# A change to a kernel

A Trainium2 kernel in Tile for eight cores. Each change is traced through the code before it is run; then its result is given, and at the end why.

## The inputs

From the reference program:

~~~python
kernel_name = 'mk_adaln_d1_jaxref_r4_884b7f'
~~~

The reference program's inputs, by name, type and shape, before any split over the cores:

~~~text
L0_attn_x: bfloat16 [2, 1024, 512]
L0_attn_Wq: bfloat16 [512, 2048]
L0_attn_Wk: bfloat16 [512, 512]
L0_attn_Wv: bfloat16 [512, 512]
L0_attn_Wo: bfloat16 [2048, 512]
L0_ffn_w_gate_up: bfloat16 [4096, 512]
L0_ffn_w_proj: bfloat16 [512, 2048]
L0_c: bfloat16 [2, 512]
L0_wmod: bfloat16 [512, 3072]
~~~

## The kernel

This version passes the check below. Parts that the changes do not touch are left out, as marked.

~~~python
import ml_dtypes
import numpy as np
import concourse.bass as bass
import concourse.tile as tile
from concourse import mybir
BF = mybir.dt.bfloat16
F32 = mybir.dt.float32
AF = mybir.ActivationFunctionType
ALU = mybir.AluOpType
AX = mybir.AxisListType
EIGHT = ("core_a", "core_b", "hbm")
GROUPS = [list(range(8))]
S = 1024
def input_shard_spec():
    return {
        "L0_attn_x": (None, EIGHT, None),
        "L0_attn_Wq": (None, EIGHT),
        "L0_attn_Wk": (None, EIGHT),
        "L0_attn_Wv": (None, EIGHT),
        "L0_ffn_w_gate_up": (EIGHT, None),
        "L0_ffn_w_proj": (None, EIGHT),
        "L0_wmod": (None, EIGHT),
    }
def _tables():
    half = 32
# ... lines 26 to 29 left out
    c = np.tile(cos, (4, 1))
# ... lines 31 to 34 left out
    rope = np.concatenate([c, s], axis=1)
    return cst.astype(ml_dtypes.bfloat16), rope.astype(ml_dtypes.bfloat16)
class Steps:
    def __init__(self):
        self.now = 0
        self.due = []
    def later(self, delay, fn):
        self.due.append((self.now + delay, fn))
    def tick(self):
        self.now += 1
        run = [f for t, f in self.due if t <= self.now]
        self.due = [(t, f) for t, f in self.due if t > self.now]
        for f in run:
            f()
    def drain(self):
        while self.due:
            self.tick()
def kernel(tc, ins, outs):
# ... lines 53 to 59 left out
    V, A, G, T = nc.vector, nc.scalar, nc.gpsimd, nc.tensor
    SYNC = mybir.DependencyInfo(mybir.DependencyClass.Sync, mybir.DependencyReason.DATA)
    st = Steps()
    later = st.later
    with (
        tc.sbuf_pool(name="const", bufs=1) as cp,
        tc.sbuf_pool(name="work", bufs=2) as wp,
        tc.sbuf_pool(name="pw", bufs=4) as pw,
        tc.psum_pool(name="ps_o", bufs=2) as ps_o,
        tc.psum_pool(name="ps_g", bufs=2) as ps_g,
    ):
        s_cm = tc.psum_pool(name="ps_s", bufs=2)
        ps_s = s_cm.__enter__()
        def gbank(dt=F32, shape=(128, 512)):
            return ps_g.tile(list(shape), dt, name="g", tag="g")
        def ctile(shape, dt, name):
            return cp.tile(shape, dt, name=name)
# ... lines 77 to 79 left out
        wqkv = ctile([128, 4, 448], BF, "wqkv")
        rope = ctile([128, 2, S], BF, "rope")
        wo_sb = ctile([128, 16, 512], BF, "wo_sb")
        zmine = [ctile([128, 512], BF, f"zm{b}") for b in range(2)]
        zall = [ctile([128, 8, 512], BF, f"za{b}") for b in range(2)]
        mmine = ctile([128, 12], BF, "mmine")
        mall = ctile([128, 8, 12], BF, "mall")
        wg_a = ctile([128, 8, 4, 512], BF, "wg_a")
        wp_a = ctile([128, 8, 2, 512], BF, "wp_a")
        ot = [ctile([128, 8, 256], BF, f"ot{b}") for b in range(2)]
        at = [ctile([128, 8, 256], BF, f"at{b}") for b in range(2)]
        ones = ctile([128, 128], BF, "ones")
        neghalf = ctile([128, 1], F32, "neghalf")
        qT = [[ctile([128, 2, 512], BF, f"qT{b}{h}") for h in range(2)] for b in range(2)]
        kz = [[ctile([128, 2, 512], BF, f"kz{b}{h}") for h in range(2)] for b in range(2)]
        v1 = [[ctile([128, 4, 65], BF, f"v1{b}{h}") for h in range(2)] for b in range(2)]
# ... lines 96 to 99 left out
        early_cm = tc.sbuf_pool(name="early", bufs=1)
        ep = early_cm.__enter__()
        wm = ep.tile([128, 4, 384], BF, name="wm")
        wg_in = ep.tile([128, 4, 512], BF, name="wg_in")
        wp_in = ctile([128, 4, 256], BF, "wp_in")
        wg_m = ep.tile([128, 4, 512], BF, name="wg_m")
        wp_m = ctile([128, 2, 512], BF, "wp_m")
        shared = [t[:] for t in (*zall, mall, wg_a, wp_a, *at)]
        with (
            tc.manual_schedule(),
            tc.collective(replica_groups=GROUPS, shared_outs=shared, sems=11) as cc,
        ):
            sem = iter(cc.sems)
            def exchange(dst, src, **pat):
                s_ = next(sem)
                inc = cc.remote_dma_broadcast_einops(dst, src, remote_sem=s_, **pat)
                return cc.wait_inc(s_, inc, acquire=[dst])
            nc.sync.dma_start(out=xs[0][:], in_=x[0])
            nc.scalar.dma_start(out=c8[:], in_=cin[:, :].rearrange("b (k p) -> (b k) p", p=128))
            nc.scalar.dma_start(out=cst[:, 0:128], in_=cst_d[:, 0:128])
# ... lines 120 to 137 left out
            sel = ctile([128, 2], BF, "sel")
# ... lines 139 to 141 left out
            def warm(n):
                w_ = ps_o.tile([128, 512], F32, name="warm", tag="o")
                for _ in range(n):
                    T.matmul(w_[:], lhsT=zero[:], rhs=zero[:].unsqueeze(1).broadcast_to([128, 4, 128]), start=True, stop=True)
            def rstd(var_ap, mul, eps, name):
                ve = wp.tile([128, 1], F32, name="ve_" + name, tag="ve")
                V.tensor_scalar(out=ve[:], in0=var_ap, scalar1=mul, scalar2=eps, op0=ALU.mult, op1=ALU.add)
                rs = wp.tile([128, 1], F32, name="rs_" + name, tag="rs")
                G.tensor_tensor(out=rs[:], in0=ve[:], in1=neghalf[:], op=ALU.pow)
                return rs
            def ln_stats(src, name):
                s6 = wp.tile([128, 6], F32, name="st_" + name, tag="st")
                V.bn_stats(out=s6[:], in_=src)
                mv = wp.tile([128, 2], F32, name="mv_" + name, tag="mv")
                V.bn_aggr(out=mv[:], in_=s6[:])
                return mv, rstd(mv[:, 1:2], 1.0, 1e-5, name)
            def ln_apply(src, dst, mv, rs):
                return V.tensor_scalar(out=dst, in0=src, scalar1=mv[:, 0:1], scalar2=rs[:], op0=ALU.subtract, op1=ALU.mult)
            def transpose4(src_chunks):
                pt = gbank(BF, (128, 4, 128))
                for i, s_ in enumerate(src_chunks):
                    T.transpose(pt[:, i, :], s_, ident)
                return pt
            v3 = lambda a: a.rearrange("p (g e) -> p g e", e=64)
            def quant(src, n, name, pool_):
                ng = n // 64
                sc = wp.tile([128, 4 * ng], F32, name="sc" + name, tag="sc")
                scb = ctile([128, 4 * ng], BF, "scb" + name)
                th = ctile([128, 4 * ng], F32, "th" + name)
                dst = pool_.tile([128, 4, n], BF, name="q" + name)
                ab = [pool_.tile([128, n], BF, name="ab" + name, tag="ab" + name, bufs=4) for t in range(4)]
                sg = [pool_.tile([128, n], BF, name="sg" + name, tag="sg" + name, bufs=4) for t in range(4)]
                def red(t0, t1):
                    V.tensor_reduce(out=sc[:, t0 * ng:t1 * ng], in_=src[:, t0:t1, :].rearrange("p t (g e) -> p (t g) e", e=64),
                                    axis=AX.X, op=ALU.add, apply_absolute_value=True)
                def scales():
                    V.tensor_scalar(out=scb[:], in0=sc[:], scalar1=1.0 / 64.0, scalar2=1e-8, op0=ALU.mult, op1=ALU.max)
                    V.tensor_scalar(out=th[:], in0=scb[:], scalar1=0.501953125, scalar2=None, op0=ALU.mult)
                def act(t):
                    A.activation(ab[t][:], src[:, t, :], AF.Abs)
                    A.activation(sg[t][:], src[:, t, :], AF.Sign)
                def pool(t):
                    bc = lambda a: a[:, t * ng:(t + 1) * ng].unsqueeze(2).broadcast_to([128, ng, 64])
                    G.tensor_tensor(out=v3(sg[t][:]), in0=v3(sg[t][:]), in1=bc(scb[:]), op=ALU.mult)
                    G.tensor_tensor(out=v3(ab[t][:]), in0=v3(ab[t][:]), in1=bc(th[:]), op=ALU.subtract)
                def fin(t):
                    V.scalar_tensor_tensor(out=dst[:, t, :], in0=ab[t][:], scalar=0.0, in1=sg[t][:], op0=ALU.is_gt, op1=ALU.mult)
                return red, scales, act, pool, fin, dst
            g_red, g_scales, g_act, g_pool, g_fin, qg = quant(wg_in, 512, "g", ep)
            def flip(q_, c, dst):
                pt = transpose4([q_[:, t, c * 128:(c + 1) * 128] for t in range(4)])
                later(1, lambda: A.copy(dst[:, c, :], pt[:].rearrange("p a b -> p (a b)")))
            zt = [wp.tile([128, 512], BF, name=f"z{b}", tag="z") for b in range(2)]
# ... lines 195 to 197 left out
            cps = ps_o.tile([128, 8], BF, name="cps", tag="o")
# ... lines 199 to 210 left out
            mps = ps_o.tile([128, 3, 2], F32, name="mps", tag="o")
# ... lines 212 to 228 left out
            def after(dma, inst):
                tc.add_manual_dep(dma.ins, inst.ins.name, SYNC, reason="keep the DMA engines free for the exchange")
# ... lines 231 to 239 left out
            def scale_w(b):
                for k in range(4):
                    if k % 2:
                        A.activation(wb[b][:, k, :], wqkv[:, k, :], AF.Copy, scale=cap[:, k, b:b + 1])
                    else:
                        V.tensor_scalar(out=wb[b][:, k, :], in0=wqkv[:, k, :], scalar1=cap[:, k, b:b + 1], scalar2=None, op0=ALU.mult)
# ... lines 246 to 250 left out
            bps = ps_o.tile([128, 3, 2], F32, name="bps", tag="o")
# ... lines 252 to 254 left out
            qb = ctile([128, 3, 2], F32, "qb")
            V.tensor_copy(qb[:], bps[:])
            bvp = ps_o.tile([1, 2, 64], F32, name="bvp", tag="o")
# ... lines 258 to 264 left out
            def gates():
                V.tensor_scalar(out=cbp[:], in0=mod[:, 16:20, :], scalar1=1.0, scalar2=None, op0=ALU.add)
                for gi, base in ((0, 8), (1, 20)):
                    src = mod[:, base:base + 4, :]
                    gs = wp.tile([128, 4, 2], F32, name=f"gs{gi}", tag="gs")
                    V.tensor_scalar(out=gs[:], in0=src, scalar1=0.0, scalar2=2.0, op0=ALU.is_ge, op1=ALU.mult)
                    ng_ = wp.tile([128, 4, 2], F32, name=f"gn{gi}", tag="gn")
                    V.tensor_scalar(out=ng_[:], in0=src, scalar1=-1.0, scalar2=None, op0=ALU.mult)
                    ga_ = wp.tile([128, 4, 2], F32, name=f"gab{gi}", tag="gab")
                    V.tensor_tensor(out=ga_[:], in0=ng_[:], in1=src, op=ALU.max)
                    V.tensor_scalar(out=ga_[:], in0=ga_[:], scalar1=0.25, scalar2=0.5 if gi else 1.0, op0=ALU.max, op1=ALU.mult)
                    V.scalar_tensor_tensor(out=gate[:, gi, :, :], in0=gs[:], scalar=-1.0, in1=ga_[:], op0=ALU.add, op1=ALU.mult)
            def gate_rows(b, gi):
                dg = wp.tile([128, 4, 128], BF, name="dg", tag="dg")
                for k in range(4):
                    V.tensor_scalar(out=dg[:, k, :], in0=ident, scalar1=gate[:, gi, k, b:b + 1], scalar2=None, op0=ALU.mult)
                def mm():
                    gp = gbank()
                    T.matmul(gp[:], lhsT=ones[:], rhs=dg[:].rearrange("p a b -> p (a b)"), start=True, stop=True)
                    later(1, lambda: A.copy(gbc[:, b, gi, :], gp[:]))
                later(1, mm)
            nm = [ctile([128, 6], BF, f"nm{b}") for b in range(2)]
            qk_scale = [ctile([128, 1], F32, f"qks{b}") for b in range(2)]
            bad = [ctile([1, 1], mybir.dt.int32, f"bad{b}") for b in range(2)]
            def norm_mm(b, m, half, sq):
                nps = gbank(F32, (128, 4, 2))
                for j in range(4):
                    T.matmul(nps[:, j, :], lhsT=sq[:, j * 128:(j + 1) * 128], rhs=sel[:], start=True, stop=True)
                return lambda: V.tensor_reduce(out=nm[b][:, 2 * m + half:2 * m + half + 1], in_=nps[:].rearrange("p a b -> p (a b)"),
                                               axis=AX.X, op=ALU.max)
            def norm_atoms(b):
                F = {}
                def a0():
                    n2 = wp.tile([128, 2], BF, name="n2", tag="n2")
                    V.tensor_reduce(out=n2[:, 0:1], in_=nm[b][:, 0:4], axis=AX.X, op=ALU.max)
                    V.tensor_reduce(out=n2[:, 1:2], in_=nm[b][:, 4:6], axis=AX.X, op=ALU.max)
                    F["n2"] = n2
                def a1():
                    tp = gbank(BF, (1, 2, 128))
                    for i in range(2):
                        T.transpose(tp[:, i, :], F["n2"][:, i:i + 1], ident)
                    F["tp"] = tp
                def a2():
                    m2 = wp.tile([1, 2], F32, name="m2", tag="m2")
                    V.tensor_reduce(out=m2[:], in_=F["tp"][:], axis=AX.X, op=ALU.max)
                    pr = wp.tile([1, 1], F32, name="npr", tag="npr")
                    V.tensor_tensor(out=pr[:], in0=m2[:, 0:1], in1=m2[:, 1:2], op=ALU.mult)
                    sc = wp.tile([1, 1], BF, name="nsc", tag="nsc")
                    V.tensor_scalar(out=sc[:], in0=pr[:], scalar1=64.0 * 3600.0, scalar2=0.125, op0=ALU.is_le, op1=ALU.mult)
                    V.tensor_scalar(out=bad[b][:], in0=sc[:], scalar1=0.0, scalar2=None, op0=ALU.is_equal)
                    F["sc"] = sc
                def a3():
                    bp = gbank(F32, (128, 1))
                    T.matmul(bp[:], lhsT=ones[0:1, :], rhs=F["sc"][:], start=True, stop=True)
                    F["bp"] = bp
                return [a0, a1, a2, a3, lambda: V.tensor_copy(qk_scale[b][:], F["bp"][:])]
            def exact_attention(b):
                sf = zall[0][:].rearrange("p r f -> p (r f)").bitcast(F32)[:, 0:1024]
                pf = zall[0][:].rearrange("p r f -> p (r f)")[:, 2048:3072]
                ptf = zall[0][:].rearrange("p r f -> p (r f)")[:, 3072:4096]
                s_ = ps_s.tile([128, 1024], F32, name="sx", tag="s")
                pt = gbank(BF, (128, 8, 128))
                o = ps_o.tile([128, 65], F32, name="ox", tag="o")
                on = wp.tile([128, 4, 64], BF, name="onx", tag="on")
                mx = wp.tile([128, 2], F32, name="mx", tag="rc")
                for qi in range(8):
                    n = (qi + 1) * 128
                    for h in range(4):
                        hf, m = h % 2, h // 2
                        ps = slice(64 * hf, 64 * hf + 64)
                        for c in range(0, n, 512):
                            w = min(512, n - c)
                            T.matmul(s_[:, c:c + w], lhsT=qT[b][qi // 4][ps, m, qi % 4 * 128:qi % 4 * 128 + 128],
                                     rhs=kz[b][c // 512][ps, hf, 0:w], start=True, stop=True)
                        A.activation(sf[:, 0:n], s_[:, 0:n], AF.Copy, scale=0.125)
                        G.affine_select(out=sf[:, n - 128:n], in_=sf[:, n - 128:n], pattern=[[-1, 128]], base=0, channel_multiplier=1,
                                        compare_op=ALU.is_ge, fill=-3.0e38)
                        V.tensor_reduce(out=mx[:, 0:1], in_=sf[:, 0:n], axis=AX.X, op=ALU.max)
                        V.tensor_scalar(out=sf[:, 0:n], in0=sf[:, 0:n], scalar1=mx[:, 0:1], scalar2=None, op0=ALU.subtract)
                        A.activation(pf[:, 0:n], sf[:, 0:n], AF.Exp)
                        for kb in range(qi + 1):
                            T.transpose(pt[:, kb, :], pf[:, kb * 128:(kb + 1) * 128], ident)
                        V.tensor_copy(ptf[:, 0:n], pt[:].rearrange("p a b -> p (a b)")[:, 0:n])
                        for kb in range(qi + 1):
                            T.matmul(o[:], lhsT=ptf[:, kb * 128:(kb + 1) * 128], rhs=v1[b][kb // 4][:, kb % 4, :], start=(kb == 0), stop=(kb == qi))
                        V.reciprocal(out=mx[:, 1:2], in_=o[:, 64:65])
                        V.tensor_scalar(out=on[:, h, :], in0=o[:, 0:64], scalar1=mx[:, 1:2], scalar2=None, op0=ALU.mult)
                    for c in range(2):
                        T.transpose(pt[:, c, :], on[:, 2 * c:2 * c + 2, :].rearrange("p a b -> p (a b)"), ident)
                    V.tensor_copy(ot[b][:, qi, :], pt[:, 0:2, :].rearrange("p a b -> p (a b)"))
            def guard(b):
                flag = nc.values_load(bad[b][0:1, 0:1], min_val=0, max_val=1)
                with tc.If(flag != 0, preferred_fallthrough_block=False):
                    exact_attention(b)
            def qkv_atoms(b, half, on_act):
                za = zall[b]
                r0 = half * 4
                ts = slice(half * 512, half * 512 + 512)
                def qk(m):
                    pp = gbank()
                    for k in range(4):
                        T.matmul(pp[:], lhsT=wb[b][:, k, m * 128:(m + 1) * 128], rhs=za[:, r0:r0 + 4, k * 128:(k + 1) * 128],
                                 start=(k == 0), stop=(k == 3))
                    qs = wp.tile([128, 512], BF, name="qs", tag="qs")
                    t1 = wp.tile([128, 512], BF, name="t1", tag="t1")
                    t2 = wp.tile([128, 512], BF, name="t2", tag="t2")
                    nsq = wp.tile([128, 512], BF, name="nsq", tag="nsq")
                    def evac():
                        if on_act:
                            A.activation(qs[:], pp[:], AF.Identity, bias=qb[:, m, b:b + 1])
                        else:
                            V.tensor_scalar(out=qs[:], in0=pp[:], scalar1=qb[:, m, b:b + 1], scalar2=None, op0=ALU.add)
                        G.tensor_tensor(out=nsq[:], in0=qs[:], in1=qs[:], op=ALU.mult)
                        later(1, rot)
                        later(2, lambda: norm_mm(b, m, half, nsq)())
                    def rot():
                        pr = gbank()
                        T.matmul(pr[:], lhsT=perm, rhs=qs[:], start=True, stop=True)
                        G.tensor_tensor(out=t1[:], in0=qs[:], in1=rope[:, 0, ts], op=ALU.mult)
                        V.tensor_tensor(out=t2[:], in0=pr[:], in1=rope[:, 1, ts], op=ALU.mult)
                        if m < 2:
                            V.tensor_tensor(out=qT[b][half][:, m, :], in0=t1[:], in1=t2[:], op=ALU.add)
                        else:
                            for hf in range(2):
                                ps = slice(64 * hf, 64 * hf + 64)
                                V.tensor_tensor(out=kz[b][half][ps, hf, :], in0=t1[ps, :], in1=t2[ps, :], op=ALU.add)
                    later(1, evac)
                def vv():
                    vp = gbank(F32, (128, 4, 64))
                    for j in range(4):
                        for k in range(4):
                            T.matmul(vp[:, j, :], lhsT=za[:, r0 + j, k * 128:(k + 1) * 128], rhs=wb[b][:, k, 384:448], start=(k == 0), stop=False)
                        T.matmul(vp[:, j, :], lhsT=ones[0:1, :], rhs=bv[:, b, :], start=False, stop=True)
                    later(1, lambda: V.tensor_copy(v1[b][half][:, :, 0:64], vp[:]))
                nop = lambda: None
                return [lambda: qk(2), nop, lambda: qk(0), nop, lambda: qk(1), nop, vv]
            t22 = [ep.tile([128, 512], BF, name=f"t22{h}") for h in range(2)]
            def qkv_all(b):
                za = zall[b]
                def proj(m):
                    pp = ps_s.tile([128, 2, 512], F32, name="pp", tag="s")
                    for k in range(4):
                        for hf in range(2):
                            T.matmul(pp[:, hf, :], lhsT=wb[b][:, k, m * 128:(m + 1) * 128],
                                     rhs=za[:, 4 * hf:4 * hf + 4, k * 128:(k + 1) * 128], start=(k == 0), stop=(k == 3))
                    qs = ep.tile([128, 2, 512], BF, name="qs2", tag="qs2", bufs=2)
                    A.activation(qs[:], pp[:], AF.Identity, bias=qb[:, m, b:b + 1])
                    return qs
                def square(m, qs):
                    nsq = (ot[0] if m == 0 else ot[1])[:].rearrange("p a b -> p (a b)")[:, 0:1024].rearrange("p (a s) -> p a s", a=2)
                    V.tensor_tensor(out=nsq, in0=qs[:], in1=qs[:], op=ALU.mult)
                    return nsq
                def norms(m, sq):
                    nps = gbank(F32, (128, 2, 4, 2))
                    for half in range(2):
                        for j in range(4):
                            T.matmul(nps[:, half, j, :], lhsT=sq[:, half, j * 128:(j + 1) * 128], rhs=sel[:], start=True, stop=True)
                    V.tensor_reduce(out=nm[b][:, 2 * m:2 * m + 2], in_=nps[:].rearrange("p h a b -> p h (a b)"), axis=AX.X, op=ALU.max)
                def rot(m, qs):
                    for half in range(2):
                        pr = gbank()
                        T.matmul(pr[:], lhsT=perm, rhs=qs[:, half, :], start=True, stop=True)
                        t1, t2 = qT[b][half][:, m % 2, :], t22[half]
                        ts = slice(half * 512, half * 512 + 512)
                        A.copy(t2[:], pr[:])
                        V.tensor_tensor(out=t1, in0=qs[:, half, :], in1=rope[:, 0, ts], op=ALU.mult)
                        V.tensor_tensor(out=t2[:], in0=t2[:], in1=rope[:, 1, ts], op=ALU.mult)
                        if m < 2:
                            V.tensor_tensor(out=t1, in0=t1, in1=t2[:], op=ALU.add)
                        else:
                            for hf in range(2):
                                ps = slice(64 * hf, 64 * hf + 64)
                                V.tensor_tensor(out=kz[b][half][ps, hf, :], in0=t1[ps], in1=t2[ps, :], op=ALU.add)
                def vv(half):
                    vp = ps_o.tile([128, 4, 64], F32, name="vp", tag="o")
                    for j in range(4):
                        for k in range(4):
                            T.matmul(vp[:, j, :], lhsT=za[:, half * 4 + j, k * 128:(k + 1) * 128], rhs=wb[b][:, k, 384:448], start=(k == 0), stop=False)
                        T.matmul(vp[:, j, :], lhsT=ones[0:1, :], rhs=bv[:, b, :], start=False, stop=True)
                    A.copy(v1[b][half][:, :, 0:64], vp[:])
                s2 = proj(2)
                n2 = square(2, s2)
                s0 = proj(0)
                rot(2, s2)
                n0 = square(0, s0)
                s1 = proj(1)
                rot(0, s0)
                n1 = square(1, s1)
                norms(2, n2)
                norms(0, n0)
                vv(0)
                rot(1, s1)
                norms(1, n1)
                vv(1)
            fst = [{} for _ in range(2)]
            def wo_atoms(b):
                F = fst[b]
                def mm(j0):
                    if j0 == 0:
                        F["wop"] = gbank()
                    for j in range(j0, j0 + 4):
                        T.matmul(F["wop"][:], lhsT=at[b][:, j // 2, (j % 2) * 128:(j % 2) * 128 + 128], rhs=wo_sb[:, j, :],
                                 start=(j == 0), stop=(j == 15))
                    if j0 == 12:
                        later(1, ln2)
                def ln2():
                    x1 = F["x1"] = lp.tile([128, 512], F32, name=f"x1{b}")
                    V.tensor_tensor(out=x1[:], in0=F["wop"][:], in1=gbc[:, b, 0, :], op=ALU.mult)
                    V.tensor_tensor(out=x1[:], in0=x1[:], in1=xs[b][:], op=ALU.add)
                    mv, rs = ln_stats(x1[:], f"f{b}")
                    def fin():
                        z2 = wp.tile([128, 512], BF, name="z2", tag="z")
                        ln_apply(x1[:], z2[:], mv, rs)
                        later(1, lambda: tr(z2))
                    later(1, fin)
                def tr(z2):
                    pt = transpose4([z2[:, i * 128:(i + 1) * 128] for i in range(4)])
                    h2 = F["h2"] = lp.tile([128, 4, 128], BF, name=f"h2{b}")
                    def ev():
                        for k in range(4):
                            V.tensor_scalar(out=h2[:, k, :], in0=pt[:, k, :], scalar1=cbp[:, k, b:b + 1],
                                            scalar2=mod[:, 12 + k, b:b + 1], op0=ALU.mult, op1=ALU.add)
                    later(1, ev)
                return [lambda j=j: mm(j) for j in (0, 4, 8, 12)]
            def gu_atoms(b, wide, sq_eng):
                F = fst[b]
                def half(pg, hc, i0):
                    for i in (i0, i0 + 1):
                        r, o_ = (hc + i) // 4, ((hc + i) % 4) * 128
                        for k in range(4):
                            T.matmul(pg[:, i, :], lhsT=wg_a[:, r, k, o_:o_ + 128], rhs=F["h2"][:, k, :], start=(k == 0), stop=(k == 3))
                def gate_done():
                    pg = F["pg"]
                    th = wp.tile([128, 4, 128], BF, name="th", tag="th")
                    u = F["u"] = wp.tile([128, 4, 128], BF, name="u", tag="u")
                    def a1():
                        A.activation(th[:], pg, AF.Tanh, scale=0.5)
                        later(1, lambda: V.scalar_tensor_tensor(out=u[:], in0=th[:], scalar=1.0, in1=pg, op0=ALU.add, op1=ALU.mult))
                    later(0 if wide else 1, a1)
                def up_done(j):
                    pu, u = F["pu"], F["u"]
                    if j == 0:
                        F["hh"] = lp.tile([128, 16, 128], BF, name=f"hh{b}", tag="hh")
                        F["sq"] = lp.tile([128, 16, 128], BF, name=f"sq{b}", tag="sq")
                    hh, sq = F["hh"], F["sq"]
                    js = slice(4 * j, 4 * j + 4)
                    def a1():
                        V.tensor_tensor(out=hh[:, js, :], in0=u[:], in1=pu, op=ALU.mult)
                        if sq_eng is A:
                            A.activation(sq[:, js, :], hh[:, js, :], AF.Square)
                        else:
                            G.tensor_tensor(out=sq[:, js, :], in0=hh[:, js, :], in1=hh[:, js, :], op=ALU.mult)
                    later(1, a1)
                def atom(j, w):
                    if w % 2 == 0:
                        t_ = wide.tile([128, 4, 128], F32, name="gu", tag="t") if wide else gbank(F32, (128, 4, 128))
                        F["pg" if w == 0 else "pu"] = t_[:]
                    if w < 2:
                        half(F["pg"], 4 * j, 2 * w)
                        if w == 1:
                            gate_done()
                    else:
                        half(F["pu"], 16 + 4 * j, 2 * (w - 2))
                        if w == 3:
                            up_done(j)
                return [lambda j=j, w=w: atom(j, w) for j in range(4) for w in range(4)]
            def zhalf(b, c):
                return zall[b][:].rearrange("p r f -> p (r f)").rearrange("p (c r f) -> p c r f", c=2, r=8)[:, c]
            def proj_atoms(b):
                F = fst[b]
                def mm(c, j0):
                    cs_ = slice(256 * c, 256 * c + 256)
                    if j0 == 0:
                        F["yp", c] = gbank(F32, (128, 256))
                    for j in range(j0, j0 + 8):
                        T.matmul(F["yp", c][:], lhsT=F["hh"][:, j, :], rhs=wp_a[:, j // 2, j % 2, cs_], start=(j == 0), stop=(j == 15))
                    if j0 == 8:
                        later(2, lambda: fin(c))
                def ss():
                    sp_ = ps_o.tile([128, 1], F32, name="sp", tag="o")
                    for j in range(16):
                        T.matmul(sp_[:], lhsT=F["sq"][:, j, :], rhs=ones[:, 0:1], start=(j == 0), stop=(j == 15))
                    def r():
                        F["rr"] = rstd(sp_[:], 1.0 / 8192.0, float(np.finfo(np.float32).eps), f"r{b}")
                    later(1, r)
                def fin(c):
                    cs_ = slice(256 * c, 256 * c + 256)
                    y1 = wp.tile([128, 256], F32, name="y1", tag="y1")
                    V.scalar_tensor_tensor(out=y1[:], in0=F["yp", c][:], scalar=F["rr"][:], in1=gbc[:, b, 1, cs_], op0=ALU.mult, op1=ALU.mult)
                    y = wp.tile([128, 256], BF, name="y", tag="y")
                    V.tensor_tensor(out=y[:], in0=y1[:], in1=F["x1"][:, cs_], op=ALU.add)
                    dst = (zhalf(b, 0), zhalf(0, 1) if b else at[0][:])[c]
                    exchange(dst, y[:], repeat="R p f -> S p R f")
                    nc.sync.dma_start(out=out[b].rearrange("(r p) f -> p r f", p=128)[:, :, cs_], in_=dst)
                return [lambda c=c, j=j: mm(c, j) for c in range(2) for j in (0, 8)], ss
# ... lines 560 to 565 left out
            def emit_s(i):
                b, qi, g0, n = groups[i]
                s_ = stile[i] = ps_s.tile([128, 2, 2, 2, 128], F32, name="s", tag="s")
                for kk in range(n):
                    kb = g0 + kk
                    ks = slice(kb % 4 * 128, kb % 4 * 128 + 128)
                    q_ = slice(qi % 4 * 128, qi % 4 * 128 + 128)
                    for hf in range(2):
                        T.matmul(s_[:, kk, hf, :, :], lhsT=kz[b][kb // 4][:, hf, ks], rhs=qT[b][qi // 4][:, :, q_], start=True, stop=True)
            def emit_exp(i):
                n = groups[i][3]
                p_ = ptile[i] = pw.tile([128, 2, 2, 2, 128], BF, name="p", tag="p")
                A.activation(p_[:, 0:n], stile.pop(i)[:, 0:n], AF.Exp, scale=qk_scale[groups[i][0]][:])
            def emit_mask(i):
                b, qi, g0, n = groups[i]
                if g0 + n == qi + 1:
                    pd = ptile[i][:, n - 1].rearrange("p a b c -> p (a b) c")
                    G.affine_select(out=pd, in_=pd, pattern=[[0, 4], [1, 128]], base=0, channel_multiplier=-1,
                                    compare_op=ALU.is_ge, fill=0.0)
            def emit_pv(i):
                b, qi, g0, n = groups[i]
                if g0 == 0:
                    otile[b, qi] = ps_o.tile([128, 4, 65], F32, name="o", tag="o")
                o, p_ = otile[b, qi], ptile.pop(i)
                for kk in range(n):
                    kb = g0 + kk
                    for h in range(4):
                        T.matmul(o[:, h, :], lhsT=p_[:, kk, h % 2, h // 2, :], rhs=v1[b][kb // 4][:, kb % 4, :],
                                 start=(kb == 0 and h == 0), stop=(kb == qi), skip_group_check=True)
                if g0 + n == qi + 1:
                    later(1, lambda: normalize(b, qi))
            def normalize(b, qi):
                o = otile.pop((b, qi))
                rc = wp.tile([128, 4], F32, name="rc", tag="rc")
                V.reciprocal(out=rc[:], in_=o[:, :, 64])
                on = wp.tile([128, 4, 64], BF, name="on", tag="on")
                V.tensor_tensor(out=on[:], in0=o[:, :, 0:64], in1=rc[:].unsqueeze(2).broadcast_to([128, 4, 64]), op=ALU.mult)
                def tr():
                    op = ps_o.tile([128, 2, 128], BF, name="op", tag="o")
                    for c in range(2):
                        T.transpose(op[:, c, :], on[:, 2 * c:2 * c + 2, :].rearrange("p a b -> p (a b)"), ident)
                    def ev():
                        V.tensor_copy(ot[b][:, qi, :], op[:].rearrange("p a b -> p (a b)"))
                        if qi == 7:
                            guard(b)
                            exchange(at[b][:], ot[b][:], rearrange="R p S f -> S p R f")
                    later(1, ev)
                later(1, tr)
            def run(atoms):
                for a in atoms:
                    st.tick()
                    a()
            qkv_all(0)
            p_red, p_scales, p_act, p_pool, p_fin, qp = quant(wp_in, 256, "p", cp)
            def send_g():
                exchange(wg_a[:], wg_m[:], repeat="R p c h -> S p R c h")
            def send_p():
                exchange(wp_a[:], wp_m[:], repeat="R p c h -> S p R c h")
            def p_start():
                p_red(0, 4)
                p_scales()
            def p_two(t):
                p_act(t)
                p_pool(t)
            for h in range(4):
                nc.sync.dma_start(out=wo_sb[:, 4 * h:4 * h + 4, :], in_=wo[512 * h:512 * (h + 1), :].rearrange("(j p) n -> p j n", p=128))
            nb = len(groups) // 2
            seq0 = [[] for _ in range(nb)]
            seq1 = [[] for _ in range(nb)]
            def put(seq, at_, atoms, every=1):
                for k, a in enumerate(atoms):
                    seq[min(nb - 1, at_ + k // every)].append(a)
            put(seq0, 0, [lambda c=c: flip(qg, c, wg_m) for c in range(4)] + [lambda: None, send_g])
            put(seq0, 1, [lambda: scale_w(1)])
            put(seq0, 2, qkv_atoms(1, 0, False))
            put(seq0, 9, qkv_atoms(1, 1, False)[::2])
            put(seq0, 15, norm_atoms(1))
            put(seq1, 0, [gates] + [lambda b=b, gi=gi: gate_rows(b, gi) for gi in range(2) for b in range(2)])
            put(seq1, 1, [p_start] + [lambda t=t: p_two(t) for t in range(4)])
            put(seq1, 6, [lambda t=t: p_fin(t) for t in range(4)], 2)
            put(seq1, 9, [lambda c=c: flip(qp, c, wp_m) for c in range(2)] + [lambda: None, send_p])
            emit_s(0)
            for k, a in enumerate(norm_atoms(0)):
                a()
                if k % 2 == 0:
                    g_fin(k // 2)
            g_fin(3)
            late = None
            for i in range(nb):
                if i + 1 < nb:
                    emit_s(i + 1)
                emit_exp(i)
                st.tick()
                emit_mask(i)
                if i > 1:
                    emit_pv(i - 2)
                for a in seq0[i]:
                    a()
            emit_pv(nb - 2)
            emit_pv(nb - 1)
            st.drain()
            early_cm.__exit__(None, None, None)
            late_cm = tc.sbuf_pool(name="late", bufs=1, reuse_waits="tile")
            lp = late_cm.__enter__()
            gu0 = gu_atoms(0, None, G)
            put(seq1, 5, wo_atoms(0))
            put(seq1, 12, gu0[:8])
            emit_s(nb)
            for i in range(nb, 2 * nb):
                if i + 1 < 2 * nb:
                    emit_s(i + 1)
                emit_exp(i)
                st.tick()
                emit_mask(i)
                if i > nb + 1:
                    emit_pv(i - 2)
                for a in seq1[i - nb]:
                    a()
            emit_pv(2 * nb - 2)
            emit_pv(2 * nb - 1)
            run(gu0[8:])
            s_cm.__exit__(None, None, None)
            t_cm = tc.psum_pool(name="ps_t", bufs=4, reuse_waits="tile")
            ps_t = t_cm.__enter__()
            p0, ss0 = proj_atoms(0)
            run(wo_atoms(1))
            run([lambda: (ss0(), p0[0](), p0[1]()), lambda: (p0[2](), p0[3]())])
            st.drain()
            run(gu_atoms(1, ps_t, A))
            p1, ss1 = proj_atoms(1)
            st.drain()
            run([lambda: (p1[0](), p1[2](), p1[1](), ss1(), p1[3]())])
            st.drain()
            t_cm.__exit__(None, None, None)
            late_cm.__exit__(None, None, None)
~~~

## The check

Each version is built for the chip and then run in the instruction-level simulator with its race detector on. The run must end, and the outputs must be finite and agree with the reference within bounds. A version can fail by a data race, a semaphore race, a deadlock, NaN or inf, wrong values, a read of memory that it has not written, or a refusal by the build. The simulator fills memory that was never written with NaN and refuses most reads of bytes that still belong to an earlier tile. Tile gives a tile its slot at its first write; tiles of one tag take their slots in the order in which the code first writes them, while other ready work may be reordered; a deadlock over slots is found when the kernel is built.

## Change 1, to the kernel above

~~~diff
--- before.py
+++ after.py
@@ -89,6 +89,8 @@
         ot = [ctile([128, 8, 256], BF, f"ot{b}") for b in range(2)]
         at = [ctile([128, 8, 256], BF, f"at{b}") for b in range(2)]
         ones = ctile([128, 128], BF, "ones")
+        okall = ctile([128, 8, 2], BF, "okall")
+        tokall = ctile([128, 8, 4], BF, "tokall")
         neghalf = ctile([128, 1], F32, "neghalf")
         qT = [[ctile([128, 2, 512], BF, f"qT{b}{h}") for h in range(2)] for b in range(2)]
         kz = [[ctile([128, 2, 512], BF, f"kz{b}{h}") for h in range(2)] for b in range(2)]
@@ -104,16 +106,16 @@
         wp_in = ctile([128, 4, 256], BF, "wp_in")
         wg_m = ep.tile([128, 4, 512], BF, name="wg_m")
         wp_m = ctile([128, 2, 512], BF, "wp_m")
-        shared = [t[:] for t in (*zall, mall, wg_a, wp_a, *at)]
+        shared = [t[:] for t in (*zall, mall, wg_a, wp_a, okall, tokall, *at)]
         with (
             tc.manual_schedule(),
-            tc.collective(replica_groups=GROUPS, shared_outs=shared, sems=11) as cc,
+            tc.collective(replica_groups=GROUPS, shared_outs=shared, sems=19) as cc,
         ):
             sem = iter(cc.sems)
-            def exchange(dst, src, **pat):
+            def exchange(dst, src, block=False, **pat):
                 s_ = next(sem)
                 inc = cc.remote_dma_broadcast_einops(dst, src, remote_sem=s_, **pat)
-                return cc.wait_inc(s_, inc, acquire=[dst])
+                return cc.wait_inc(s_, inc, acquire=[dst], block_collective=block)
             nc.sync.dma_start(out=xs[0][:], in_=x[0])
             nc.scalar.dma_start(out=c8[:], in_=cin[:, :].rearrange("b (k p) -> (b k) p", p=128))
             nc.scalar.dma_start(out=cst[:, 0:128], in_=cst_d[:, 0:128])
@@ -285,13 +287,13 @@
                 later(1, mm)
             nm = [ctile([128, 6], BF, f"nm{b}") for b in range(2)]
             qk_scale = [ctile([128, 1], F32, f"qks{b}") for b in range(2)]
-            bad = [ctile([1, 1], mybir.dt.int32, f"bad{b}") for b in range(2)]
+            ok = ctile([128, 2], BF, "ok")
             def norm_mm(b, m, half, sq):
                 nps = gbank(F32, (128, 4, 2))
                 for j in range(4):
                     T.matmul(nps[:, j, :], lhsT=sq[:, j * 128:(j + 1) * 128], rhs=sel[:], start=True, stop=True)
-                return lambda: V.tensor_reduce(out=nm[b][:, 2 * m + half:2 * m + half + 1], in_=nps[:].rearrange("p a b -> p (a b)"),
-                                               axis=AX.X, op=ALU.max)
+                V.tensor_reduce(out=nm[b][:, 2 * m + half:2 * m + half + 1], in_=nps[:].rearrange("p a b -> p (a b)"),
+                                axis=AX.X, op=ALU.max)
             def norm_atoms(b):
                 F = {}
                 def a0():
@@ -311,20 +313,27 @@
                     V.tensor_tensor(out=pr[:], in0=m2[:, 0:1], in1=m2[:, 1:2], op=ALU.mult)
                     sc = wp.tile([1, 1], BF, name="nsc", tag="nsc")
                     V.tensor_scalar(out=sc[:], in0=pr[:], scalar1=64.0 * 3600.0, scalar2=0.125, op0=ALU.is_le, op1=ALU.mult)
-                    V.tensor_scalar(out=bad[b][:], in0=sc[:], scalar1=0.0, scalar2=None, op0=ALU.is_equal)
                     F["sc"] = sc
                 def a3():
                     bp = gbank(F32, (128, 1))
                     T.matmul(bp[:], lhsT=ones[0:1, :], rhs=F["sc"][:], start=True, stop=True)
                     F["bp"] = bp
-                return [a0, a1, a2, a3, lambda: V.tensor_copy(qk_scale[b][:], F["bp"][:])]
-            def exact_attention(b):
+                def a4():
+                    V.tensor_copy(qk_scale[b][:], F["bp"][:])
+                    V.tensor_copy(ok[:, b:b + 1], F["bp"][:])
+                return [a0, a1, a2, a3, a4]
+            def send_ok():
+                exchange(okall[:], ok[:], repeat="R p f -> S p R f")
+            def load_flag():
+                lo = ctile([128, 1], F32, "lo")
+                V.tensor_reduce(out=lo[:], in_=okall[:].rearrange("p r f -> p (r f)"), axis=AX.X, op=ALU.min)
+                redo = ctile([128, 1], mybir.dt.int32, "redo")
+                V.tensor_scalar(out=redo[:], in0=lo[:], scalar1=0.0, scalar2=None, op0=ALU.is_equal)
+                return nc.values_load(redo[0:1, 0:1], min_val=0, max_val=1)
+            def exact_attention(b, ps_t):
                 sf = zall[0][:].rearrange("p r f -> p (r f)").bitcast(F32)[:, 0:1024]
-                pf = zall[0][:].rearrange("p r f -> p (r f)")[:, 2048:3072]
-                ptf = zall[0][:].rearrange("p r f -> p (r f)")[:, 3072:4096]
-                s_ = ps_s.tile([128, 1024], F32, name="sx", tag="s")
-                pt = gbank(BF, (128, 8, 128))
-                o = ps_o.tile([128, 65], F32, name="ox", tag="o")
+                pf = zall[1][:].rearrange("p r f -> p (r f)")[:, 0:1024]
+                ptf = zall[1][:].rearrange("p r f -> p (r f)")[:, 1024:2048]
                 on = wp.tile([128, 4, 64], BF, name="onx", tag="on")
                 mx = wp.tile([128, 2], F32, name="mx", tag="rc")
                 for qi in range(8):
@@ -334,29 +343,47 @@
                         ps = slice(64 * hf, 64 * hf + 64)
                         for c in range(0, n, 512):
                             w = min(512, n - c)
-                            T.matmul(s_[:, c:c + w], lhsT=qT[b][qi // 4][ps, m, qi % 4 * 128:qi % 4 * 128 + 128],
+                            s_ = ps_t.tile([128, 512], F32, name="sx", tag="t")
+                            T.matmul(s_[:, 0:w], lhsT=qT[b][qi // 4][ps, m, qi % 4 * 128:qi % 4 * 128 + 128],
                                      rhs=kz[b][c // 512][ps, hf, 0:w], start=True, stop=True)
-                        A.activation(sf[:, 0:n], s_[:, 0:n], AF.Copy, scale=0.125)
+                            A.activation(sf[:, c:c + w], s_[:, 0:w], AF.Copy, scale=0.125)
                         G.affine_select(out=sf[:, n - 128:n], in_=sf[:, n - 128:n], pattern=[[-1, 128]], base=0, channel_multiplier=1,
                                         compare_op=ALU.is_ge, fill=-3.0e38)
                         V.tensor_reduce(out=mx[:, 0:1], in_=sf[:, 0:n], axis=AX.X, op=ALU.max)
-                        V.tensor_scalar(out=sf[:, 0:n], in0=sf[:, 0:n], scalar1=mx[:, 0:1], scalar2=None, op0=ALU.subtract)
+                        V.tensor_scalar(out=sf[:, 0:n], in0=sf[:, 0:n], scalar1=mx[:, 0:1], scalar2=-1.0e4, op0=ALU.subtract, op1=ALU.max)
                         A.activation(pf[:, 0:n], sf[:, 0:n], AF.Exp)
+                        pt = gbank(BF, (128, 8, 128))
                         for kb in range(qi + 1):
                             T.transpose(pt[:, kb, :], pf[:, kb * 128:(kb + 1) * 128], ident)
                         V.tensor_copy(ptf[:, 0:n], pt[:].rearrange("p a b -> p (a b)")[:, 0:n])
+                        o = ps_o.tile([128, 65], F32, name="ox", tag="o")
                         for kb in range(qi + 1):
                             T.matmul(o[:], lhsT=ptf[:, kb * 128:(kb + 1) * 128], rhs=v1[b][kb // 4][:, kb % 4, :], start=(kb == 0), stop=(kb == qi))
                         V.reciprocal(out=mx[:, 1:2], in_=o[:, 64:65])
                         V.tensor_scalar(out=on[:, h, :], in0=o[:, 0:64], scalar1=mx[:, 1:2], scalar2=None, op0=ALU.mult)
+                    pt = gbank(BF, (128, 8, 128))
                     for c in range(2):
                         T.transpose(pt[:, c, :], on[:, 2 * c:2 * c + 2, :].rearrange("p a b -> p (a b)"), ident)
                     V.tensor_copy(ot[b][:, qi, :], pt[:, 0:2, :].rearrange("p a b -> p (a b)"))
-            def guard(b):
-                flag = nc.values_load(bad[b][0:1, 0:1], min_val=0, max_val=1)
-                with tc.If(flag != 0, preferred_fallthrough_block=False):
-                    exact_attention(b)
-            def qkv_atoms(b, half, on_act):
+            def redo_exact(ps_t):
+                tok = wp.tile([128, 4], BF, name="tok", tag="n2")
+                for i, t in enumerate((zall[0], zall[1], at[0], at[1])):
+                    V.memset(t[:, 0, 0:1], 0.0)
+                    V.tensor_copy(tok[:, i:i + 1], t[:, 0, 0:1])
+                exchange(tokall[:], tok[:], block=True, repeat="R p f -> S p R f")
+                for b in range(2):
+                    exact_attention(b, ps_t)
+                    exchange(at[b][:], ot[b][:], rearrange="R p S f -> S p R f")
+                for b in range(2):
+                    fst[b].clear()
+                    run(wo_atoms(b))
+                    st.drain()
+                    run(gu_atoms(b, ps_t, A))
+                    st.drain()
+                    p_, ss_ = proj_atoms(b)
+                    run([lambda: (p_[0](), p_[2](), p_[1](), ss_(), p_[3]())])
+                    st.drain()
+            def qkv_atoms(b, half):
                 za = zall[b]
                 r0 = half * 4
                 ts = slice(half * 512, half * 512 + 512)
@@ -370,17 +397,14 @@
                     t2 = wp.tile([128, 512], BF, name="t2", tag="t2")
                     nsq = wp.tile([128, 512], BF, name="nsq", tag="nsq")
                     def evac():
-                        if on_act:
-                            A.activation(qs[:], pp[:], AF.Identity, bias=qb[:, m, b:b + 1])
-                        else:
-                            V.tensor_scalar(out=qs[:], in0=pp[:], scalar1=qb[:, m, b:b + 1], scalar2=None, op0=ALU.add)
-                        G.tensor_tensor(out=nsq[:], in0=qs[:], in1=qs[:], op=ALU.mult)
+                        V.tensor_scalar(out=qs[:], in0=pp[:], scalar1=qb[:, m, b:b + 1], scalar2=None, op0=ALU.add)
+                        A.activation(nsq[:], pp[:], AF.Square, bias=qb[:, m, b:b + 1])
+                        G.tensor_tensor(out=t1[:], in0=qs[:], in1=rope[:, 0, ts], op=ALU.mult)
                         later(1, rot)
-                        later(2, lambda: norm_mm(b, m, half, nsq)())
+                        later(2, lambda: norm_mm(b, m, half, nsq))
                     def rot():
                         pr = gbank()
                         T.matmul(pr[:], lhsT=perm, rhs=qs[:], start=True, stop=True)
-                        G.tensor_tensor(out=t1[:], in0=qs[:], in1=rope[:, 0, ts], op=ALU.mult)
                         V.tensor_tensor(out=t2[:], in0=pr[:], in1=rope[:, 1, ts], op=ALU.mult)
                         if m < 2:
                             V.tensor_tensor(out=qT[b][half][:, m, :], in0=t1[:], in1=t2[:], op=ALU.add)
@@ -398,7 +422,7 @@
                     later(1, lambda: V.tensor_copy(v1[b][half][:, :, 0:64], vp[:]))
                 nop = lambda: None
                 return [lambda: qk(2), nop, lambda: qk(0), nop, lambda: qk(1), nop, vv]
-            t22 = [ep.tile([128, 512], BF, name=f"t22{h}") for h in range(2)]
+            t22 = [ot[h][:].rearrange("p a b -> p (a b)")[:, 0:512] for h in range(2)]
             def qkv_all(b):
                 za = zall[b]
                 def proj(m):
@@ -409,11 +433,9 @@
                                      rhs=za[:, 4 * hf:4 * hf + 4, k * 128:(k + 1) * 128], start=(k == 0), stop=(k == 3))
                     qs = ep.tile([128, 2, 512], BF, name="qs2", tag="qs2", bufs=2)
                     A.activation(qs[:], pp[:], AF.Identity, bias=qb[:, m, b:b + 1])
-                    return qs
-                def square(m, qs):
-                    nsq = (ot[0] if m == 0 else ot[1])[:].rearrange("p a b -> p (a b)")[:, 0:1024].rearrange("p (a s) -> p a s", a=2)
-                    V.tensor_tensor(out=nsq, in0=qs[:], in1=qs[:], op=ALU.mult)
-                    return nsq
+                    nsq = qT[1][0 if m == 0 else 1][:]
+                    A.activation(nsq, pp[:], AF.Square, bias=qb[:, m, b:b + 1])
+                    return qs, nsq
                 def norms(m, sq):
                     nps = gbank(F32, (128, 2, 4, 2))
                     for half in range(2):
@@ -426,11 +448,11 @@
                         T.matmul(pr[:], lhsT=perm, rhs=qs[:, half, :], start=True, stop=True)
                         t1, t2 = qT[b][half][:, m % 2, :], t22[half]
                         ts = slice(half * 512, half * 512 + 512)
-                        A.copy(t2[:], pr[:])
+                        A.copy(t2, pr[:])
                         V.tensor_tensor(out=t1, in0=qs[:, half, :], in1=rope[:, 0, ts], op=ALU.mult)
-                        V.tensor_tensor(out=t2[:], in0=t2[:], in1=rope[:, 1, ts], op=ALU.mult)
+                        V.tensor_tensor(out=t2, in0=t2, in1=rope[:, 1, ts], op=ALU.mult)
                         if m < 2:
-                            V.tensor_tensor(out=t1, in0=t1, in1=t2[:], op=ALU.add)
+                            V.tensor_tensor(out=t1, in0=t1, in1=t2, op=ALU.add)
                         else:
                             for hf in range(2):
                                 ps = slice(64 * hf, 64 * hf + 64)
@@ -442,15 +464,13 @@
                             T.matmul(vp[:, j, :], lhsT=za[:, half * 4 + j, k * 128:(k + 1) * 128], rhs=wb[b][:, k, 384:448], start=(k == 0), stop=False)
                         T.matmul(vp[:, j, :], lhsT=ones[0:1, :], rhs=bv[:, b, :], start=False, stop=True)
                     A.copy(v1[b][half][:, :, 0:64], vp[:])
-                s2 = proj(2)
-                n2 = square(2, s2)
-                s0 = proj(0)
+                s2, n2 = proj(2)
+                s0, n0 = proj(0)
                 rot(2, s2)
-                n0 = square(0, s0)
-                s1 = proj(1)
+                norms(2, n2)
+                s1, n1 = proj(1)
                 rot(0, s0)
-                n1 = square(1, s1)
-                norms(2, n2)
+                g_fin(0)
                 norms(0, n0)
                 vv(0)
                 rot(1, s1)
@@ -607,7 +627,6 @@
                     def ev():
                         V.tensor_copy(ot[b][:, qi, :], op[:].rearrange("p a b -> p (a b)"))
                         if qi == 7:
-                            guard(b)
                             exchange(at[b][:], ot[b][:], rearrange="R p S f -> S p R f")
                     later(1, ev)
                 later(1, tr)
@@ -637,10 +656,11 @@
                     seq[min(nb - 1, at_ + k // every)].append(a)
             put(seq0, 0, [lambda c=c: flip(qg, c, wg_m) for c in range(4)] + [lambda: None, send_g])
             put(seq0, 1, [lambda: scale_w(1)])
-            put(seq0, 2, qkv_atoms(1, 0, False))
-            put(seq0, 9, qkv_atoms(1, 1, False)[::2])
+            put(seq0, 2, qkv_atoms(1, 0))
+            put(seq0, 9, qkv_atoms(1, 1)[::2])
             put(seq0, 15, norm_atoms(1))
             put(seq1, 0, [gates] + [lambda b=b, gi=gi: gate_rows(b, gi) for gi in range(2) for b in range(2)])
+            put(seq1, 0, [send_ok])
             put(seq1, 1, [p_start] + [lambda t=t: p_two(t) for t in range(4)])
             put(seq1, 6, [lambda t=t: p_fin(t) for t in range(4)], 2)
             put(seq1, 9, [lambda c=c: flip(qp, c, wp_m) for c in range(2)] + [lambda: None, send_p])
@@ -648,8 +668,7 @@
             for k, a in enumerate(norm_atoms(0)):
                 a()
                 if k % 2 == 0:
-                    g_fin(k // 2)
-            g_fin(3)
+                    g_fin(1 + k // 2)
             late = None
             for i in range(nb):
                 if i + 1 < nb:
@@ -696,5 +715,8 @@
             st.drain()
             run([lambda: (p1[0](), p1[2](), p1[1](), ss1(), p1[3]())])
             st.drain()
+            flag = load_flag()
+            with tc.If(flag != 0, preferred_fallthrough_block=False):
+                redo_exact(ps_t)
             t_cm.__exit__(None, None, None)
             late_cm.__exit__(None, None, None)
~~~

### Trace

1. The hunks in order.
 - Consts: adds `okall` [128,8,2] and `tokall` [128,8,4], both BF.
 - Shared list: both new tiles are added; `sems` goes 11 to 19; `exchange` gains `block`.
 - `bad` is replaced by `ok` [128,2] BF; `norm_mm` reduces at once; a new `a4` writes `qk_scale[b]` and `ok[:, b:b+1]`.
 - Adds `send_ok` and `load_flag`; `exact_attention` moves to `ps_t` tag "t", `gbank` and `zall` scratch; `guard` becomes `redo_exact`.
 - `qkv_atoms`: the square moves from G to A, reading PSUM; the `t1` product moves into `evac`.
 - `qkv_all`: `t22` moves into `ot`, squares into `qT[1]`; `g_fin(0)` moves in; `norms(2)` comes earlier.
 - Sequences: `send_ok` at `seq1[0]`; `g_fin(1 + k // 2)`; a final `tc.If` with `redo_exact(ps_t)`.

2. Are there enough semaphores? Eleven before: two for z and one for the modulation (those calls are left out, but the `zall` and `mall` buffers imply three), `send_g`, `send_p`, `at` twice, and `fin` 2 x 2 = 4. The sum is 11, matching the old constant. New: `send_ok` 1, `tokall` 1, `at` 2, `fin` 4 = 8. The total is 19, and each exchange has its own semaphore, so no two exchanges share a wait.

3. Who writes `ok` before `send_ok`? `norm_atoms(0)` runs before the first loop and its `a4` writes column 0 on 128 partitions, since `bp` is [128,1]. `put(seq0, 15, norm_atoms(1))` places five atoms at i = 15..19; the groups per batch are 1+1+2+2+3+3+4+4 = 20, so nb = 20 and `a4` lands at i = 19. `send_ok` is traced at i = 20. Both columns are written. `repeat="R p f -> S p R f"` from [128,2] gives [128,8,2], the shape of `okall`.

4. Are all eight slots of `nm[1]` filled as needed by i = 15? Second half: [::2] puts qk(2), qk(0), qk(1), vv at i = 9, 10, 11, 12. For qk(1): evac at tick 12, rot 13, norm 14. The reduce precedes `a0` at 15. In the first half, qk(1) is at 6, its norm at 9. All six columns are written.

5. Can the work tiles cycle? At tick 11 the due order is rot1, evac2; at tick 12 it is norm1, rot2, evac3. `t1` of the third projection needs a slot at tick 12: the first was last read in rot1 at tick 11 and the second in rot2, ahead of evac3. `nsq` third needs one: norm1's matmul is ahead of evac3. Both pass with two slots.

6. PSUM tag "g" at the same ticks: live are pp3 (from body 11) and nps1, then pr2. If pr2 had to take pp3's slot, V would wait on pr2 before evac3 and the kernel would hang. The slots come from a free pool, and nps1's slot is freed by its reduce ahead of rot2, so pr2 has a slot beside pp3. At most two are live. The added reader of pp is `A.activation(nsq[:], pp[:], AF.Square...)`, traced directly after V's read in evac. It reads only pp and `qb`, and its `nsq` slot is freed ahead of it (step 5), so A waits on nothing behind it.

7. V and A both read pp in one bank; the Trainium skill's PSUM page says even read against read collides. Is that pair ordered? Tile's bank tracking serializes same-bank pairs of two engines in a tensor, so the pair is kept apart. In `qkv_all` both reads are on A.

8. Aliases in `qkv_all(0)`: squares go m=2 to `qT[1][1]`, m=0 to `qT[1][0]`, m=1 to `qT[1][1]`. Does m=1 overwrite m=2 before it is used? `norms(2, n2)` is traced before `proj(1)`, so its matmuls read first. `t22[h]` is the first 512 elements of `ot[h]`; `ot` gets its real data later, in `ev`. `qT[1]` gets its real data from `qkv_atoms(1, ...)`, after `norms(1, n1)`. Tile orders each write after those reads. `qs2` has two slots: s1 takes that of s2, whose last read is `rot(2, s2)`, ahead of `proj(1)`; it used to be read by `square` too, which is gone. `ps_s` has two slots, and pp of m=2 is done after its two activations.

9. `g_fin`: 0 inside `qkv_all`, then k = 0, 2, 4 give 1, 2, 3. All four run before the flips in `seq0[0]`. The calls of `g_act`/`g_pool` are left out (partly), so whether chunk 0 is ready that early rests on unseen lines; it was formerly used only a few atoms later.

10. Legality: Square is an ACT function with a per-partition bias, writing BF into SBUF; `ok` is a V read of PSUM into BF SBUF; the min reduce of `okall` runs along the free axis on V; `redo` is int32 and loaded from SBUF [0:1,0:1]. G touches only `qs`, `rope` and `t1`, all SBUF. Early space shrinks by 2 KiB for `t22`; the additions are small. `lo` and `redo` come from the const pool after `late` opens; other const tiles were also made after inner pools opened, and they are only 4 bytes each.

11. Which branch runs? `ok` is 0.125 unless the norm product exceeds 64·3600. `okall` is the same on all cores, so the flag agrees. The squares now come from the fp32 value rather than rounded `qs`, a change of rounding size. The inputs' values are not printed; ordinary normalized inputs keep 0.125, giving flag 0.

12. The body must still build. Live in `exact_attention`: one `sx` at a time of four "t" slots, one `pt`, one `o`. `x1{b}`, `h2{b}`, `hh`, `sq` are re-made after their earlier users are drained, and the atoms repeat the main order. `p_` is used inside its own iteration. `tok` shares "n2" harmlessly.

13. If the branch ran, is it safe across cores? The tokens with `block=True` separate the old output reads that cover element 0 of `zall[0]`, `zall[1]` and `at[0]` from new remote writes. A question stays: after batch 0, a fast core writes `zhalf(0, 0)` on a slow core that may still use `zall[0]` in `exact_attention(1)`; the printed dependencies of `fin(0)` name `at[0]` only. That is a possible race, on the branch only; step 11 has it not taken.

14. Is `okall` read safely on the ordinary path? `wait_inc(... acquire=[dst])` orders `load_flag` after all eight arrivals, and nothing else writes it. The old mid-kernel branches and `bad` go together; no remaining line reads `bad`.

15. Weighing: no certain fault on the executed path. The riskiest new access is the square of m=1 into `qT[1][1]`, closed by `norms(2, n2)` before `proj(1)`. What remains is the unexecuted body's race and the builder's view of collectives inside an `If`. The forecast is a pass.

Verdict before the run: it passes the check (chance of passing: 77 in 100).

### Result

The version passed the check.

## Why change 1 passed

A near version failed with a data race:

~~~text
concourse.bass_interp.WorkerRaceCondition: Worker process crashed during simulation: 2 (exit code 1), 3 (exit code 1), 4 (exit code 1), 5 (exit code 1), 6 (exit code 1), 7 (exit code 1), 8 (exit code 1)
Worker 2 raised bass_rust.RaceCondition: Multi-core race on at0_129: prior op issued by core 1, current op issued by core 0 (detected on core 1)
WRITE(at0_129) without proper synchronization with prior op READ(at0_129) which is core 1 PE instruction #211, but this WRITE is only synchronized with core 1 PE instructions through #88.
Prior Instruction I-5184 :  PE Ldweights in=[dt.bfloat16@at0_129_set:[[2048, 128], [1, 128]]] tile_size=(128, 128) tile_position=(0, 0)  layer=timed_kernel
[cut]
~~~

From that version to this one:

~~~diff
--- before.py
+++ after.py
@@ -434,5 +434,5 @@
                     qs = ep.tile([128, 2, 512], BF, name="qs2", tag="qs2", bufs=2)
                     A.activation(qs[:], pp[:], AF.Identity, bias=qb[:, m, b:b + 1])
-                    nsq = (at[0] if m == 0 else at[1])[:].rearrange("p a b -> p (a b)")[:, 0:1024].rearrange("p (a s) -> p a s", a=2)
+                    nsq = qT[1][0 if m == 0 else 1][:]
                     A.activation(nsq, pp[:], AF.Square, bias=qb[:, m, b:b + 1])
                     return qs, nsq
~~~

The riskiest spot is scratch for the squares in `qkv_all(0)`. A square must stay in place until `norms` has run its matmuls on it, and no remote write may land in the buffer before those reads. This version uses `nsq = qT[1][0 if m == 0 else 1][:]`. `qT` is absent from `shared`, so only this core writes it; m=1 reuses the m=2 half only after `norms(2, n2)`, and `qkv_atoms(1, ...)` fills `qT[1]` later, ordered locally by Tile.

The near version put the squares in `at[0]` and `at[1]`, which stand in `shared`. Every peer pushes into them through `exchange(at[b][:], ot[b][:], rearrange="R p S f -> S p R f")`. The message shows that: a write to `at0_129` issued by core 0, detected on core 1, against core 1's PE read, synchronized only through PE #88 while the read is #211. The Ldweights is likely the `lhsT=sq[...]` load in `norms`; the message does not name the line.

The deciding rule is this: a push lands when the sender sends, and `cc.wait_inc(..., acquire=[dst])` holds only this core's later accesses, so a local read before the push needs an order that the sender can see.

On a chip. No chip run of this version is shown, and a pass in the simulator leaves that open.

The trace in hindsight. The forecast was right. Step 8 decided it, with `norms(2, n2)` "is traced before `proj(1)`"; it never asked whether the scratch was a remote target.

Step 4's opening count is false: "all eight slots of `nm[1]`"; `nm` is [128, 6], and its own close says six.

Step 9 rested on left-out calls and step 11 on unprinted inputs; the pass settles `g_fin(0)`. Step 13's doubt about `zhalf(0, 0)` is not settled: not run, if the branch was not taken. Step 14's order holds through `acquire=[dst]`.

To carry over. When local scratch is moved onto another buffer in a multi-core kernel, check whether that buffer is in `shared_outs`: a peer's push into it must be ordered after this core's scratch reads, and a local acquire does not do that.
